# A change to a kernel

A Trainium2 kernel in Tile for eight cores. Each change is traced through the code before it is run; then its result is given, and at the end why.

## The reference

~~~python
import numpy as np
import jax
import jax.numpy as jnp
def _softmax(x, axis=-1):
    return jax.nn.softmax(x, axis=axis)
def _gelu(x):
    return jax.nn.gelu(x, approximate=True)
def _silu(x):
    return jax.nn.silu(x)
def _sigmoid(x):
    return jax.nn.sigmoid(x)
def _layernorm(x, axis=-1, eps=1e-05):
    m = jnp.mean(x, axis=axis, keepdims=True)
    v = jnp.var(x, axis=axis, keepdims=True)
    return (x - m) / jnp.sqrt(v + eps)
def _scatter_add(tgt, idx, src, axis=0):
    return tgt.at[idx].add(src)
def _segment_sum(src, seg, n):
    return jax.ops.segment_sum(src, seg, n)
kernel_name = 'mk_seq_preln_d1_jaxref_r4_f75eec'
def setup_float32(seed: int=0):
    np.random.seed(seed)
    _w = jnp.asarray
    def _L0_attn_setup():
        import jax, jax.numpy as jnp
        import numpy as np
        D_IN = 256
        D_OUT = 256
        key = jax.random.key(0)
        kx, kq, kk, kv = jax.random.split(key, 4)
        x = jax.random.normal(kx, (4, 512, D_IN), dtype=jnp.float32)
        s = 1.0 / np.sqrt(D_IN)
        Wq = jax.random.uniform(kq, (D_IN, D_OUT), jnp.float32, -s, s)
        Wk = jax.random.uniform(kk, (D_IN, D_OUT), jnp.float32, -s, s)
        Wv = jax.random.uniform(kv, (D_IN, D_OUT), jnp.float32, -s, s)
        return {'x': x, 'Wq': Wq, 'Wk': Wk, 'Wv': Wv}
    _L0_attn_in = _L0_attn_setup()
    def _L0_ffn_setup():
        import jax, jax.numpy as jnp
        import numpy as np
        B, S, H = (2, 512, 256)
        E_ROUTED = 8
        TOP_K = 2
        I = 512
        key = jax.random.key(0)
        ks = jax.random.split(key, 9)
        s = 0.02
        return {'x': jax.random.normal(ks[0], (B, S, H), dtype=jnp.float32), 'shared_gate': jax.random.normal(ks[1], (I, H), dtype=jnp.float32) * s, 'shared_up': jax.random.normal(ks[2], (I, H), dtype=jnp.float32) * s, 'shared_down': jax.random.normal(ks[3], (H, I), dtype=jnp.float32) * s, 'gate_w': jax.random.normal(ks[4], (E_ROUTED, H, I), dtype=jnp.float32) * s, 'up_w': jax.random.normal(ks[5], (E_ROUTED, H, I), dtype=jnp.float32) * s, 'down_w': jax.random.normal(ks[6], (E_ROUTED, I, H), dtype=jnp.float32) * s, 'router_w': jax.random.normal(ks[7], (E_ROUTED, H), dtype=jnp.float32) * s, 'routing_bias': jnp.zeros((E_ROUTED,), dtype=jnp.float32)}
    _L0_ffn_in = _L0_ffn_setup()
    _d = {'L0_attn_x': _L0_attn_in['x'], 'L0_attn_Wq': _L0_attn_in['Wq'], 'L0_attn_Wk': _L0_attn_in['Wk'], 'L0_attn_Wv': _L0_attn_in['Wv'], 'L0_ffn_shared_gate': _L0_ffn_in['shared_gate'], 'L0_ffn_shared_up': _L0_ffn_in['shared_up'], 'L0_ffn_shared_down': _L0_ffn_in['shared_down'], 'L0_ffn_gate_w': _L0_ffn_in['gate_w'], 'L0_ffn_up_w': _L0_ffn_in['up_w'], 'L0_ffn_down_w': _L0_ffn_in['down_w'], 'L0_ffn_router_w': _L0_ffn_in['router_w'], 'L0_ffn_routing_bias': _L0_ffn_in['routing_bias']}
    _x0 = _d['L0_attn_x']
    _d['L0_attn_x'] = jax.random.normal(jax.random.fold_in(jax.random.key(0), 1), (8, 512, 256), dtype=_x0.dtype)
    del _x0
    return _d
def reference_float32(L0_attn_x, L0_attn_Wq, L0_attn_Wk, L0_attn_Wv, L0_ffn_shared_gate, L0_ffn_shared_up, L0_ffn_shared_down, L0_ffn_gate_w, L0_ffn_up_w, L0_ffn_down_w, L0_ffn_router_w, L0_ffn_routing_bias):
    def _L0_attn_ref(x, Wq, Wk, Wv):
        import jax, jax.numpy as jnp
        import numpy as np
        D_IN = 256
        D_OUT = 256
        n = x.shape[1]
        q = jnp.einsum('bnd,de->bne', x, Wq)
        k = jnp.einsum('bnd,de->bne', x, Wk)
        v = jnp.einsum('bnd,de->bne', x, Wv)
        scores = jnp.einsum('bqe,bke->bqk', q, k)
        causal = jnp.tril(jnp.ones((n, n), dtype=bool))
        scores = jnp.where(causal, scores, -jnp.inf)
        attn = jax.nn.softmax(scores / jnp.sqrt(jnp.float32(k.shape[-1])), axis=-1)
        return jnp.einsum('bqk,bke->bqe', attn, v)
    def _L0_ffn_ref(x, shared_gate, shared_up, shared_down, gate_w, up_w, down_w, router_w, routing_bias):
        import jax, jax.numpy as jnp
        import numpy as np
        B, S, H = (2, 512, 256)
        E_ROUTED = 8
        TOP_K = 2
        I = 512
        b, s, h = x.shape
        shared = jnp.einsum('bsi,hi->bsh', jax.nn.silu(jnp.einsum('bsh,ih->bsi', x, shared_gate)) * jnp.einsum('bsh,ih->bsi', x, shared_up), shared_down)
        logits = jnp.einsum('bsh,eh->bse', x, router_w) + routing_bias
        probs = jax.nn.sigmoid(logits)
        scores, indices = jax.lax.top_k(probs, TOP_K)
        scores = scores / jnp.sum(scores, axis=-1, keepdims=True)
        t = b * s
        xf = x.reshape(t, h)
        idx = indices.reshape(t, TOP_K)
        sc = scores.reshape(t, TOP_K)
        w = jnp.zeros((t, E_ROUTED), dtype=x.dtype)
        w = w.at[jnp.arange(t)[:, None], idx].add(sc)
        g = jax.nn.silu(jnp.einsum('th,ehi->tei', xf, gate_w))
        u = jnp.einsum('th,ehi->tei', xf, up_w)
        combined = jnp.einsum('tei,eih,te->th', g * u, down_w, w)
        return shared + combined.reshape(b, s, h)
    x = L0_attn_x
    x = x + _L0_attn_ref(_layernorm(x, axis=-1), L0_attn_Wq, L0_attn_Wk, L0_attn_Wv)
    x = x + _L0_ffn_ref(_layernorm(x, axis=-1), L0_ffn_shared_gate, L0_ffn_shared_up, L0_ffn_shared_down, L0_ffn_gate_w, L0_ffn_up_w, L0_ffn_down_w, L0_ffn_router_w, L0_ffn_routing_bias)
    return x
_drawn_inputs = setup_float32
def setup_float32(seed=0):
    import zlib
    import numpy as np
    out = dict(_drawn_inputs(seed))
    spreads = {'L0_ffn_routing_bias': (0.0, 0.8)}
    factors = {'L0_ffn_gate_w': 3.398,
     'L0_ffn_up_w': 3.355,
     'L0_ffn_down_w': 3.355,
     'L0_ffn_router_w': 3.923,
     'L0_ffn_shared_gate': 2.858,
     'L0_ffn_shared_up': 2.692,
     'L0_ffn_shared_down': 2.703}
    for name, (base, spread) in spreads.items():
        noise = np.random.default_rng([zlib.crc32(name.encode()), seed]).standard_normal(out[name].shape)
        drawn = base * np.exp(spread * noise) if base else spread * noise
        out[name] = jnp.asarray(drawn.astype(out[name].dtype))
    for name, factor in factors.items():
        out[name] = (out[name] * factor).astype(out[name].dtype)
    return out
def setup_inputs():
    return {k: jnp.asarray(v).astype(jnp.bfloat16) for k, v in setup_float32(0).items()}
def reference(**inputs):
    out = reference_float32(**{k: v.astype(jnp.float32) for k, v in inputs.items()})
    return jax.tree.map(lambda v: v.astype(jnp.bfloat16), out)
~~~

## The kernel

This version passes the check below.

~~~python
import contextlib
from concourse import bass, dve_ops, mybir
from concourse.libnrt import (
    PhysicalAddress,
    get_dma_mask_from_physical,
    logical_to_physical_core_id,
)
from concourse.masks import make_identity
ALL = ("core_a", "core_b", "hbm")
BF = mybir.dt.bfloat16
F16 = mybir.dt.float16
F32 = mybir.dt.float32
I32 = mybir.dt.int32
U32 = mybir.dt.uint32
ALU = mybir.AluOpType
ACT = mybir.ActivationFunctionType
AX = mybir.AxisListType
ENG = mybir.EngineType
EPS = 1e-5
def input_shard_spec():
    return {"L0_attn_x": (ALL, None, None)}
def kernel(tc, ins, outs):
    nc = tc.nc
    out = outs[0]
    x_d = ins["L0_attn_x"][0].rearrange("(n p) d -> p n d", p=128)
    with contextlib.ExitStack() as es:
        cpool = es.enter_context(tc.sbuf_pool(name="consts", bufs=1))
        wpool = es.enter_context(tc.sbuf_pool(name="weights", bufs=1))
        apool = es.enter_context(tc.sbuf_pool(name="acts", bufs=1))
        tpool = es.enter_context(tc.sbuf_pool(name="tmp", bufs=3))
        psA = es.enter_context(tc.psum_pool(name="psA", bufs=7))
        psR = es.enter_context(tc.psum_pool(name="psR", bufs=1))
        def ps(shape, dt=F32):
            return psA.tile(shape, dt, name="psa", tag="psa")
        x = [apool.tile([128, 2, 256], BF, name=f"x{h}") for h in range(2)]
        nc.sync.dma_start(out=x[0][:], in_=x_d[:, 0:2, :])
        nc.scalar.dma_start(out=x[1][:], in_=x_d[:, 2:4, :])
        wqkv = []
        for i, k in enumerate(("Wq", "Wk", "Wv")):
            t = wpool.tile([128, 2, 256], BF, name=k)
            (nc.scalar if i == 0 else nc.sync).dma_start(out=t[:], in_=ins["L0_attn_" + k].rearrange("(c p) e -> p c e", p=128))
            wqkv.append(t)
        Wq, Wk, Wv = wqkv
        rw = wpool.tile([8, 256], BF, name="rw")
        nc.sync.dma_start(out=rw[:], in_=ins["L0_ffn_router_w"][:, :])
        rb = wpool.tile([1, 8], BF, name="rb")
        nc.sync.dma_start(out=rb[:], in_=ins["L0_ffn_routing_bias"].rearrange("(o e) -> o e", o=1))
        sraw = []
        for k in ("shared_gate", "shared_up"):
            t = wpool.tile([128, 4, 256], BF, name="raw_" + k)
            nc.sync.dma_start(out=t[:], in_=ins["L0_ffn_" + k].rearrange("(c p) h -> p c h", p=128))
            sraw.append(t)
        sdraw = wpool.tile([128, 2, 512], BF, name="raw_sd")
        nc.sync.dma_start(out=sdraw[:], in_=ins["L0_ffn_shared_down"].rearrange("(c p) i -> p c i", p=128))
        gW, uW, dW = [], [], []
        for e in range(8):
            g = wpool.tile([128, 2, 512], BF, name=f"gw{e}")
            u = wpool.tile([128, 2, 512], BF, name=f"uw{e}")
            d = wpool.tile([128, 4, 256], BF, name=f"dw{e}")
            nc.sync.dma_start(out=g[:], in_=ins["L0_ffn_gate_w"][e].rearrange("(c p) i -> p c i", p=128))
            nc.sync.dma_start(out=u[:], in_=ins["L0_ffn_up_w"][e].rearrange("(c p) i -> p c i", p=128))
            nc.sync.dma_start(out=d[:], in_=ins["L0_ffn_down_w"][e].rearrange("(c p) h -> p c h", p=128))
            gW.append(g)
            uW.append(u)
            dW.append(d)
        epsc = cpool.tile([128, 1], F32, name="epsc")
        nc.vector.memset(epsc[:], EPS)
        scr = cpool.tile([128, 1], F32, name="scr")
        warm = cpool.tile([128, 512], BF, name="warm")
        nc.vector.memset(warm[:], 0.0)
        ident = cpool.tile([128, 128], BF, name="ident")
        make_identity(nc, ident[:])
        identh = cpool.tile([128, 128], F16, name="identh")
        nc.gpsimd.tensor_copy(identh[:], ident[:])
        cmask = cpool.tile([128, 128], BF, name="cmask")
        nc.gpsimd.memset(cmask[:], 0.0)
        nc.gpsimd.affine_select(
            out=cmask[:], in_=cmask[:], compare_op=ALU.is_ge, fill=1e30,
            base=0, pattern=[[-1, 128]], channel_multiplier=1,
        )
        mhalf = cpool.tile([128, 2], F32, name="mhalf")
        nc.gpsimd.memset(mhalf[:], -0.5)
        ones = cpool.tile([128, 128], BF, name="ones")
        nc.gpsimd.memset(ones[:], 1.0)
        tri = cpool.tile([128, 128], BF, name="tri")
        nc.gpsimd.affine_select(
            out=tri[:], in_=ones[:], compare_op=ALU.is_gt, fill=0.0,
            base=0, pattern=[[1, 128]], channel_multiplier=-1,
        )
        def iota(name, shape, pattern, dt, base=0, mult=0):
            t = cpool.tile(shape, dt, name=name)
            nc.gpsimd.iota(t[:], pattern=pattern, base=base, channel_multiplier=mult, allow_small_or_imprecise_dtypes=True)
            return t
        iota8 = iota("iota8", [128, 2, 2, 8], [[0, 4], [1, 8]], F32)
        iota2s = iota("iota2s", [128, 512], [[2, 512]], F16)
        iotat = iota("iotat", [128, 256], [[1, 256]], F16)
        slotid = iota("slotid", [128, 4], [[128, 4]], F32, mult=1)
        lowc = cpool.tile([1, 16], F32, name="lowc")
        nc.gpsimd.memset(lowc[:, 0:8], 1.0)
        nc.gpsimd.memset(lowc[:, 8:16], 0.0)
        tidw, wtp, xsp, yp = [], [], [], []
        for h in range(2):
            t = iota(f"tidw{h}", [128, 2, 9], [[128, 2], [0, 9]], F16, mult=1)
            tidw.append(t)
            t = cpool.tile([128, 2, 9], F32, name=f"wtp{h}")
            nc.gpsimd.memset(t[:], 0.0)
            wtp.append(t)
            t = apool.tile([128, 2, 768], BF, name=f"xsp{h}")
            nc.gpsimd.memset(t[:, :, 512:768], 0.0)
            xsp.append(t)
            yp.append(apool.tile([128, 2, 768], BF, name=f"yp{h}"))
        ybuf = []
        for i in range(2):
            t = apool.tile([128, 2, 256], BF, name=f"ybuf{i}")
            nc.gpsimd.memset(t[:], 0.0)
            ybuf.append(t)
        es.enter_context(tc.manual_schedule(engines={ENG.PE, ENG.Activation, ENG.DVE}))
        pw = ps([128, 512])
        for i in range(8):
            nc.tensor.matmul(pw[:], lhsT=warm[:, 0:128], rhs=warm[:], start=True, stop=True, skip_group_check=True)
        Rt = psR.tile([128, 2, 128], F32, name="R", tag="R")
        R = [Rt[:, h, :] for h in range(2)]
        qT = apool.tile([128, 2, 512], BF, name="qT")
        kT = apool.tile([128, 2, 512], BF, name="kT")
        V = [apool.tile([128, 2, 256], BF, name=f"V{h}") for h in range(2)]
        rT = wpool.tile([128, 2, 8], BF, name="rT")
        x2 = [apool.tile([128, 2, 256], F32, name=f"x2{h}") for h in range(2)]
        xh = [apool.tile([128, 2, 256], F16, name=f"xh{h}") for h in range(2)]
        xT = [apool.tile([128, 2, 256], F16, name=f"xT{h}") for h in range(2)]
        sg = wpool.tile([128, 2, 512], BF, name="sg")
        su = wpool.tile([128, 2, 512], BF, name="su")
        sd = wpool.tile([128, 4, 256], BF, name="sd")
        hS = [apool.tile([128, 4, 256], BF, name=f"hS{h}") for h in range(2)]
        yo = [apool.tile([128, 2, 256], BF, name=f"yo{h}") for h in range(2)]
        act_copy, dve_copy = nc.scalar.copy, nc.vector.tensor_copy
        st = [apool.tile([128, 2, 6], F32, name=f"st{h}") for h in range(2)]
        mv = [apool.tile([128, 2, 2], F32, name=f"mv{h}") for h in range(2)]
        rs = [apool.tile([128, 2], F32, name=f"rs{h}") for h in range(2)]
        xn = [apool.tile([128, 2, 256], BF, name=f"xn{h}") for h in range(2)]
        xnT = [apool.tile([128, 2, 256], BF, name=f"xnT{h}") for h in range(2)]
        def ln_stats(h, n):
            nc.vector.bn_stats(st[h][:, n, :], x[h][:, n, :])
            nc.vector.bn_aggr(mv[h][:, n, :], st[h][:, n, :])
        def ln_root(h):
            nc.scalar.activation(rs[h][:], mv[h][:, :, 1], ACT.Sqrt, bias=epsc[:])
        def ln_norm(h):
            nc.vector.reciprocal(rs[h][:], rs[h][:])
            for n in range(2):
                nc.vector.tensor_scalar(out=xn[h][:, n, :], in0=x[h][:, n, :], scalar1=mv[h][:, n, 0:1], scalar2=rs[h][:, n : n + 1],
                                        op0=ALU.subtract, op1=ALU.mult)
        def ln_T(h):
            p = ps([128, 2, 256], BF)
            for n in range(2):
                for c in range(2):
                    nc.tensor.transpose(p[:, c, n * 128 : (n + 1) * 128], xn[h][:, n, c * 128 : (c + 1) * 128], ident[:])
            dve_copy(xnT[h][:], p[:])
        def proj(W, h):
            p = ps([128, 2, 256])
            for e in range(2):
                for c in range(2):
                    if W is Wv:
                        nc.tensor.matmul(p[:, e, :], lhsT=xnT[h][:, c, e * 128 : (e + 1) * 128], rhs=Wv[:, c, :], start=c == 0, stop=c == 1)
                    else:
                        nc.tensor.matmul(p[:, e, :], lhsT=W[:, c, e * 128 : (e + 1) * 128], rhs=xnT[h][:, c, :], start=c == 0, stop=c == 1)
            return p
        def q_evac(p, h, on_act):
            dst = qT[:, :, h * 256 : (h + 1) * 256]
            if on_act:
                nc.scalar.activation(dst, p[:], ACT.Copy, scale=-1.0 / 16)
            else:
                nc.vector.tensor_scalar(out=dst, in0=p[:], scalar1=-1.0 / 16, scalar2=None, op0=ALU.mult)
        S, m, P, rsum, ri, PT = {}, {}, {}, {}, {}, {}
        def scores(i):
            w = (i + 1) * 128
            S[i] = ps([128, 512])
            for e in range(2):
                nc.tensor.matmul(S[i][:, :w], lhsT=qT[:, e, i * 128 : w], rhs=kT[:, e, :w], start=e == 0, stop=False, skip_group_check=True)
            nc.tensor.matmul(S[i][:, i * 128 : w], lhsT=ident[:], rhs=cmask[:], start=False, stop=True, skip_group_check=True)
        def rowmax(i):
            m[i] = tpool.tile([128, 1], F32, name="m")
            nc.vector.tensor_reduce(m[i][:], S[i][:, : (i + 1) * 128], axis=AX.X, op=ALU.min)
        def expo(i):
            w = (i + 1) * 128
            P[i] = tpool.tile([128, 512], BF, name="P")
            rsum[i] = tpool.tile([128, 1], F32, name="rsum")
            nc.scalar.activation(P[i][:, :w], S[i][:, :w], ACT.Exp, bias=m[i][:], scale=-1.0, accum_out=rsum[i][:])
        def p_T(i):
            pt = ps([128, 512], BF)
            for j in range(i + 1):
                nc.tensor.transpose(pt[:, j * 128 : (j + 1) * 128], P[i][:, j * 128 : (j + 1) * 128], ident[:])
            S[i] = pt
        def p_evac(i):
            w = (i + 1) * 128
            PT[i] = tpool.tile([128, 512], BF, name="PT")
            dve_copy(PT[i][:, :w], S[i][:, :w])
            ri[i] = tpool.tile([128, 1], F32, name="ri")
            nc.vector.reciprocal(ri[i][:], rsum[i][:])
        def pv(i):
            o = ps([128, 256])
            for j in range(i + 1):
                nc.tensor.matmul(o[:], lhsT=PT[i][:, j * 128 : (j + 1) * 128], rhs=V[j // 2][:, j % 2, :], start=j == 0, stop=j == i)
            P[i] = o
        st2 = [apool.tile([128, 2, 6], F32, name=f"st2{h}") for h in range(2)]
        mv2 = [apool.tile([128, 2, 2], F32, name=f"mv2{h}") for h in range(2)]
        rs2 = [apool.tile([128, 2], F32, name=f"rs2{h}") for h in range(2)]
        def resid(i):
            h, n = i // 2, i % 2
            nc.vector.scalar_tensor_tensor(out=x2[h][:, n, :], in0=P[i][:], scalar=ri[i][:], in1=x[h][:, n, :], op0=ALU.mult, op1=ALU.add)
            nc.vector.bn_stats(st2[h][:, n, :], x2[h][:, n, :])
            nc.vector.bn_aggr(mv2[h][:, n, :], st2[h][:, n, :])
        def ln2_root(h):
            nc.vector.tensor_scalar(out=rs2[h][:], in0=mv2[h][:, :, 1], scalar1=EPS, scalar2=None, op0=ALU.add)
            nc.gpsimd.tensor_tensor(out=rs2[h][:], in0=rs2[h][:], in1=mhalf[:], op=ALU.pow)
        def ln2_norm(h):
            for n in range(2):
                nc.vector.tensor_scalar(out=xh[h][:, n, :], in0=x2[h][:, n, :], scalar1=mv2[h][:, n, 0:1], scalar2=rs2[h][:, n : n + 1],
                                        op0=ALU.subtract, op1=ALU.mult)
        def ln2_T(h):
            p = ps([128, 2, 256], F16)
            for n in range(2):
                for c in range(2):
                    nc.tensor.transpose(p[:, c, n * 128 : (n + 1) * 128], xh[h][:, n, c * 128 : (c + 1) * 128], identh[:])
            dve_copy(xT[h][:], p[:])
        def logits(h):
            for n in range(2):
                lg = R[h][:, n * 8 : (n + 1) * 8]
                nc.tensor.matmul(lg, lhsT=ones[0:1, :], rhs=rb[:], start=True, stop=False, skip_group_check=True)
                for c in range(2):
                    nc.tensor.matmul(lg, lhsT=xT[h][:, c, n * 128 : (n + 1) * 128], rhs=rT[:, c, :], start=False, stop=c == 1, skip_group_check=True)
            ex[h] = apool.tile([128, 2, 8], F32, name=f"ex{h}")
            nc.scalar.activation(ex[h][:], R[h][:, 0:16].rearrange("p (n e) -> p n e", n=2), ACT.Exp, scale=-1.0)
        ex, mx, og, mif, ci, pos, sm, df, Pd, vals, swt, dds = ({} for _ in range(12))
        def topk(h):
            pr = tpool.tile([128, 2, 8], F32, name="pr")
            nc.vector.tensor_scalar(out=ex[h][:], in0=ex[h][:], scalar1=1.0, scalar2=None, op0=ALU.add)
            nc.vector.reciprocal(pr[:], ex[h][:])
            mx[h] = apool.tile([128, 2, 8], F32, name=f"mx{h}")
            mi = tpool.tile([128, 2, 8], U32, name="mi")
            for n in range(2):
                nc.vector.max(mx[h][:, n, :], pr[:, n, :])
            for n in range(2):
                nc.vector.max_index(mi[:, n, :], mx[h][:, n, :], pr[:, n, :])
            mif = tpool.tile([128, 2, 2], F32, name="mif")
            dve_copy(mif[:], mi[:, :, 0:2])
            og[h] = apool.tile([128, 2, 2, 16], BF, name=f"og{h}")
            mb = mif[:].unsqueeze(3).to_broadcast([128, 2, 2, 8])
            nc.vector.tensor_tensor(out=og[h][:, :, :, 8:16], in0=iota8[:], in1=mb, op=ALU.is_gt)
            nc.vector.tensor_tensor(out=og[h][:, :, :, 0:8], in0=iota8[:], in1=mb, op=ALU.is_equal)
        def ranks(h):
            o = og[h]
            for n in range(2):
                rk = R[h][:, 32 + n * 8 : 40 + n * 8]
                for q in range(4):
                    nc.tensor.matmul(rk, lhsT=ones[:], rhs=o[:, q // 2, q % 2, 8:16], start=q == 0, stop=False, skip_group_check=True)
                if n:
                    for k in range(2):
                        nc.tensor.matmul(rk, lhsT=ones[:], rhs=o[:, 0, k, 0:8], start=False, stop=False, skip_group_check=True)
                for k in range(2):
                    nc.tensor.matmul(rk, lhsT=tri[:], rhs=o[:, n, k, 0:8], start=False, stop=k == 1, skip_group_check=True)
            cnt = R[h][:, 16:32]
            for q in range(4):
                nc.tensor.matmul(cnt, lhsT=ones[:], rhs=o[:, q // 2, q % 2, :], start=q == 0, stop=q == 3, skip_group_check=True)
        def positions(h):
            pm = tpool.tile([128, 2, 2, 8], F32, name="pm")
            rkb = R[h][:, 32:48].rearrange("p (n e) -> p n e", n=2).unsqueeze(2).to_broadcast([128, 2, 2, 8])
            nc.vector.tensor_tensor(out=pm[:], in0=og[h][:, :, :, 0:8], in1=rkb, op=ALU.mult)
            pos = tpool.tile([128, 2, 2], F32, name="pos")
            nc.vector.tensor_reduce(pos[:], pm[:], axis=AX.X, op=ALU.add)
            sm[h] = apool.tile([128, 2], F32, name=f"smp{h}")
            df[h] = apool.tile([128, 2], F32, name=f"dfp{h}")
            nc.vector.scalar_tensor_tensor(out=sm[h][:], in0=pos[:, :, 0], scalar=-1.0, in1=pos[:, :, 1], op0=ALU.mult, op1=ALU.subtract)
            nc.vector.tensor_tensor(out=df[h][:], in0=pos[:, :, 0], in1=pos[:, :, 1], op=ALU.subtract)
            nc.vector.scalar_tensor_tensor(out=df[h][:], in0=df[h][:], scalar=-1.0, in1=df[h][:], op0=ALU.mult, op1=ALU.max)
            dds[h] = []
            for n in range(2):
                dd = tpool.tile([128, 512], F16, name="dd")
                nc.scalar.activation(dd[:], iota2s[:], ACT.Abs, bias=sm[h][:, n : n + 1])
                dds[h].append(dd)
            ci[h] = apool.tile([1, 16], I32, name=f"ci{h}")
            nc.vector.tensor_tensor(out=ci[h][:], in0=R[h][0:1, 16:32], in1=lowc[:], op=ALU.max)
        def onehots(h):
            Pd[h] = apool.tile([128, 2, 512], F16, name=f"Pd{h}")
            for n in range(2):
                nc.vector.tensor_scalar(out=Pd[h][:, n, :], in0=dds[h][n][:], scalar1=df[h][:, n : n + 1], scalar2=None, op0=ALU.is_equal)
        def dispatch(h):
            for c in range(2):
                p = ps([128, 512])
                for n in range(2):
                    nc.tensor.matmul(p[:], lhsT=xh[h][:, n, c * 128 : (c + 1) * 128], rhs=Pd[h][:, n, :], start=n == 0, stop=n == 1)
                (dve_copy if c else act_copy)(xsp[h][:, c, 0:512], p[:])
            why = "counts and prefix sums of 512 one-hot rows, clamped from below on the vector engine"
            _, ns = nc.values_load_multi_w_load_instructions(ci[h][:, 0:8], engines=[ENG.PE, ENG.Activation, ENG.DVE], min_val=1, max_val=256,
                                                             skip_runtime_bounds_check_because=why)
            _, offs = nc.values_load_multi_w_load_instructions(ci[h][:, 8:16], engines=[ENG.DVE, ENG.Pool], min_val=0, max_val=512,
                                                               skip_runtime_bounds_check_because=why)
            vals[h] = (ns, offs)
        def choice_weights(h):
            s2 = tpool.tile([128, 2], F32, name="s2")
            nc.vector.tensor_tensor(out=s2[:], in0=mx[h][:, :, 0], in1=mx[h][:, :, 1], op=ALU.add)
            nc.vector.reciprocal(s2[:], s2[:])
            wk = tpool.tile([128, 2, 2], F32, name="wk")
            nc.vector.tensor_tensor(out=wk[:], in0=mx[h][:, :, 0:2], in1=s2[:].unsqueeze(2).to_broadcast([128, 2, 2]), op=ALU.mult)
            ow = tpool.tile([128, 2, 2, 8], F32, name="ow")
            nc.vector.tensor_tensor(out=ow[:], in0=og[h][:, :, :, 0:8], in1=wk[:].unsqueeze(3).to_broadcast([128, 2, 2, 8]), op=ALU.mult)
            nc.vector.tensor_tensor(out=wtp[h][:, :, 1:9], in0=ow[:, :, 0, :], in1=ow[:, :, 1, :], op=ALU.add)
            nc.vector.tensor_tensor(out=tidw[h][:, :, 1:9], in0=wtp[h][:, :, 1:9], in1=wtp[h][:, :, 0:8], op=ALU.subtract)
            for s in range(4):
                for n in range(2):
                    nc.tensor.matmul(R[h][:, 64 + s * 9 : 73 + s * 9], lhsT=Pd[h][:, n, s * 128 : (s + 1) * 128], rhs=tidw[h][:, n, :],
                                     start=n == 0, stop=n == 1, skip_group_check=True)
        def slot_weights(h):
            ge = tpool.tile([128, 4, 8], F32, name="ge")
            nc.vector.tensor_tensor(out=ge[:], in0=slotid[:].unsqueeze(2).to_broadcast([128, 4, 8]),
                                    in1=R[h][:, 24:32].unsqueeze(1).to_broadcast([128, 4, 8]), op=ALU.is_ge)
            sl = R[h][:, 64:100].rearrange("p (s e) -> p s e", s=4)
            nc.vector.tensor_tensor(out=ge[:], in0=ge[:], in1=sl[:, :, 1:9], op=ALU.mult)
            sw = tpool.tile([128, 4], F32, name="sw")
            nc.vector.tensor_reduce(sw[:], ge[:], axis=AX.X, op=ALU.add)
            tok = tpool.tile([128, 4], F32, name="tok")
            dve_copy(tok[:], sl[:, :, 0])
            swt[h] = apool.tile([128, 4, 256], BF, name=f"Pw{h}")
            for s in range(4):
                nc.vector.tensor_scalar(out=swt[h][:, s, :], in0=iotat[:], scalar1=tok[:, s : s + 1], scalar2=sw[:, s : s + 1],
                                        op0=ALU.is_equal, op1=ALU.mult)
        def shared_T(k, eng):
            if k < 4:
                src, dst, c = sraw[k // 2], (sg, su)[k // 2], k % 2
                p = ps([128, 512], BF)
                for i in range(4):
                    nc.tensor.transpose(p[:, i * 128 : (i + 1) * 128], src[:, i, c * 128 : (c + 1) * 128], ident[:])
                eng(dst[:, c, :], p[:])
            else:
                i2 = k - 4
                p = ps([128, 2, 256], BF)
                for i in range(2):
                    for c in range(2):
                        nc.tensor.transpose(p[:, i, c * 128 : (c + 1) * 128],
                                            sdraw[:, c, (2 * i2 + i) * 128 : (2 * i2 + i + 1) * 128], ident[:])
                eng(sd[:, 2 * i2 : 2 * i2 + 2, :], p[:])
        def shared_up(h, a):
            pg = ps([128, 2, 256])
            pu = ps([128, 2, 256])
            for p, W in ((pg, sg), (pu, su)):
                for b in range(2):
                    it = 2 * a + b
                    for c in range(2):
                        nc.tensor.matmul(p[:, b, :], lhsT=W[:, c, it * 128 : (it + 1) * 128], rhs=xT[h][:, c, :], start=c == 0, stop=c == 1)
            sgt = tpool.tile([128, 2, 256], BF, name="sgt")
            nc.scalar.activation(sgt[:], pg[:], ACT.Silu)
            nc.vector.tensor_tensor(out=hS[h][:, 2 * a : 2 * a + 2, :], in0=sgt[:], in1=pu[:], op=ALU.mult)
        cr = {}
        for eng in (nc.scalar, nc.vector, nc.tensor):
            cr[eng] = tuple(eng.to_reg(v) for v in (1, 2, 256))
        shp = {}
        xsb, hTb = {}, {}
        def dims(eng, *pairs):
            one = cr[eng][0]
            return list(pairs) + [(one, one)] * (4 - len(pairs))
        def shapes(h, e):
            n = vals[h][0][e]
            z = (h * 8 + e) % 4
            pe = nc.tensor.shape_register(z)
            nc.tensor.move_shape([pe], [dims(nc.tensor, (cr[nc.tensor][0], n))])
            one, two, w256 = cr[nc.scalar]
            ai, ao = nc.scalar.shape_register(2 * z), nc.scalar.shape_register(2 * z + 1)
            nc.scalar.move_shape([ai, ao], [dims(nc.scalar, (one, n), (w256, two)), dims(nc.scalar, (one, n), (n, two))])
            one, two, w256 = cr[nc.vector]
            vi, vo = nc.vector.shape_register(2 * z), nc.vector.shape_register(2 * z + 1)
            nc.vector.move_shape([vi, vo], [dims(nc.vector, (one, n), (w256, two)), dims(nc.vector, (one, n * 2))])
            shp[h, e] = (pe, ai, ao, vi, vo)
        def xs_copy(h, e):
            xs = tpool.tile([128, 2, 256], BF, name="xs", bufs=4)
            eng = nc.vector if e == 0 else nc.gpsimd
            eng.tensor_copy(xs[:], xsp[h][:, :, bass.ds(vals[h][1][e], 256)])
            xsb[h, e] = xs
        def gate_up(h, e):
            pe, ai, ao, vi, vo = shp[h, e]
            xs = xsb[h, e]
            hT = tpool.tile([128, 4, 256], BF, name="hT")
            hTb[h, e] = hT
            for a in range(2):
                pg = ps([128, 2, 256])
                pu = ps([128, 2, 256])
                for p, W in ((pg, gW[e]), (pu, uW[e])):
                    for b in range(2):
                        it = 2 * a + b
                        for c in range(2):
                            nc.tensor.matmul(p[:, b, :].shape_from_register(pe), lhsT=W[:, c, it * 128 : (it + 1) * 128],
                                             rhs=xs[:, c, :].shape_from_register(pe), start=c == 0, stop=c == 1, skip_group_check=True)
                sgt = tpool.tile([128, 512], BF, name="sge")
                nc.scalar.activation(sgt[:].rearrange("p (b n) -> p b n", b=2).shape_from_register(ao), pg[:].shape_from_register(ai), ACT.Silu)
                nc.vector.custom_op(dve_ops.TENSOR_MUL_SAT, out=hT[:, 2 * a : 2 * a + 2, :].shape_from_register(vi),
                                    in0=pu[:].shape_from_register(vi), in1=sgt[:].shape_from_register(vo), s0=3.4e38, s1=-3.4e38)
        def down(h, e):
            pe, ai, ao, vi, vo = shp[h, e]
            py = ps([128, 2, 256])
            for c in range(2):
                for it in range(4):
                    nc.tensor.matmul(py[:, c, :].shape_from_register(pe), lhsT=dW[e][:, it, c * 128 : (c + 1) * 128],
                                     rhs=hTb[h, e][:, it, :].shape_from_register(pe), start=it == 0, stop=it == 3, skip_group_check=True)
            yb = ybuf[e % 2]
            nc.scalar.activation(yb[:].shape_from_register(ai), py[:].shape_from_register(ai), ACT.Copy)
            dve_copy(yp[h][:, :, bass.ds(vals[h][1][e], 256)], yb[:])
        om = {}
        def out_shared(h, n):
            o = ps([128, 256])
            for it in range(4):
                nc.tensor.matmul(o[:], lhsT=hS[h][:, it, n * 128 : (n + 1) * 128], rhs=sd[:, it, :], start=it == 0, stop=False)
            om[h, n] = o
        def y_T(h):
            ys = tpool.tile([128, 4, 256], BF, name="ys")
            for a in range(2):
                p = ps([128, 2, 256], BF)
                for b in range(2):
                    for c in range(2):
                        s = 2 * a + b
                        nc.tensor.transpose(p[:, b, c * 128 : (c + 1) * 128], yp[h][:, c, s * 128 : (s + 1) * 128], ident[:])
                (act_copy if a else dve_copy)(ys[:, 2 * a : 2 * a + 2, :], p[:])
            om[h] = ys
        def out_routed(h, n):
            o = om[h, n]
            for s in range(4):
                nc.tensor.matmul(o[:], lhsT=swt[h][:, s, n * 128 : (n + 1) * 128], rhs=om[h][:, s, :], start=False, stop=s == 3)
            nc.vector.tensor_tensor(out=yo[h][:, n, :], in0=o[:], in1=x2[h][:, n, :], op=ALU.add)
        ln_stats(0, 0)
        ln_stats(0, 1)
        ln_root(0)
        ln_stats(1, 0)
        ln_norm(0)
        ln_stats(1, 1)
        ln_root(1)
        nc.scalar.activation(scr[:], epsc[:], ACT.Exp)
        ln_T(0)
        ln_norm(1)
        pq0 = proj(Wq, 0)
        q_evac(pq0, 0, True)
        pk0 = proj(Wk, 0)
        ln_T(1)
        act_copy(kT[:, :, 0:256], pk0[:])
        pq1 = proj(Wq, 1)
        q_evac(pq1, 1, False)
        pk1 = proj(Wk, 1)
        act_copy(kT[:, :, 256:512], pk1[:])
        scores(0)
        scores(1)
        pv0 = proj(Wv, 0)
        rowmax(0)
        expo(0)
        rowmax(1)
        expo(1)
        dve_copy(V[0][:], pv0[:])
        scores(2)
        scores(3)
        p_T(0)
        p_evac(0)
        p_T(1)
        p_evac(1)
        rowmax(2)
        expo(2)
        pv(0)
        pv(1)
        pv1 = proj(Wv, 1)
        act_copy(V[1][:], pv1[:])
        rowmax(3)
        resid(0)
        resid(1)
        ln2_root(0)
        expo(3)
        p_T(2)
        p_evac(2)
        pr_ = ps([128, 2, 8], BF)
        for c in range(2):
            nc.tensor.transpose(pr_[:, c, :], rw[:, c * 128 : (c + 1) * 128], ident[0:8, 0:8])
        act_copy(rT[:], pr_[:])
        p_T(3)
        p_evac(3)
        ln2_norm(0)
        ln2_T(0)
        pv(2)
        logits(0)
        pv(3)
        resid(2)
        topk(0)
        shared_T(0, act_copy)
        ranks(0)
        resid(3)
        ln2_root(1)
        positions(0)
        shared_T(1, act_copy)
        shared_T(2, act_copy)
        ln2_norm(1)
        onehots(0)
        ln2_T(1)
        logits(1)
        dispatch(0)
        shapes(0, 0)
        xs_copy(0, 0)
        shared_T(3, act_copy)
        shared_T(4, dve_copy)
        shared_T(5, dve_copy)
        topk(1)
        shared_up(0, 0)
        ranks(1)
        shared_up(0, 1)
        positions(1)
        gate_up(0, 0)
        for e in range(1, 8):
            shapes(0, e)
            xs_copy(0, e)
            gate_up(0, e)
            down(0, e - 1)
            if e == 1:
                onehots(1)
            elif e == 2:
                choice_weights(0)
            elif e == 3:
                slot_weights(0)
            elif e == 4:
                choice_weights(1)
            elif e == 5:
                slot_weights(1)
            elif e == 6:
                dispatch(1)
                shapes(1, 0)
                xs_copy(1, 0)
        shared_up(1, 0)
        down(0, 7)
        shared_up(1, 1)
        gate_up(1, 0)
        for e in range(1, 8):
            shapes(1, e)
            xs_copy(1, e)
            gate_up(1, e)
            down(1, e - 1)
            if e == 1:
                y_T(0)
            elif e == 2:
                out_shared(0, 0)
                out_routed(0, 0)
            elif e == 3:
                out_shared(0, 1)
                out_routed(0, 1)
        out_shared(1, 0)
        out_shared(1, 1)
        down(1, 7)
        y_T(1)
        out_routed(1, 0)
        out_routed(1, 1)
        recv = [apool.tile([128, 8, 2, 256], BF, name="recv0")] + [apool.tile([128, 8, 256], BF, name=f"recv{i}") for i in (1, 2)]
        dst = out.rearrange("r (n p) d -> p r n d", p=128)
        def send(cc, i):
            sem = cc.sems[i]
            src = yo[0][:] if i == 0 else yo[1][:, i - 1, :]
            rows = dst[:, :, 0:2, :] if i == 0 else dst[:, :, i + 1, :]
            for arm in tc.SwitchCoreId([ENG.Pool, ENG.SP], n=128):
                rank = arm.logical % 8
                base = arm.logical - rank
                if rank:
                    tgt = logical_to_physical_core_id(base)
                    pa = PhysicalAddress.from_phys(tgt)
                    cc.remote_dma(recv[i][:, rank], src, remote_sem=sem, pid=pa.pnc, routing_id=pa.rid,
                                  dma_engine_mask=get_dma_mask_from_physical(int(arm), tgt))
                else:
                    me = int(arm)
                    total = sum(
                        get_dma_mask_from_physical(logical_to_physical_core_id(base + r), me).bit_count() for r in range(1, 8)
                    )
                    nc.sync.dma_start(out=rows[:, 0], in_=src)
                    cc.wait_entry_barrier(synchronizes=[recv[i][:]])
                    cc.wait_inc(sem, total, acquire=[recv[i][:]])
                    for n in range(2 if i == 0 else 1):
                        piece, got = (rows[:, 1:8, n, :], recv[i][:, 1:8, n, :]) if i == 0 else (rows[:, 1:8], recv[i][:, 1:8])
                        nc.sync.dma_start(out=piece, in_=got)
        with tc.collective(replica_groups=[list(range(8))], shared_outs=[r[:] for r in recv], sems=3) as cc:
            for i in range(3):
                send(cc, i)
~~~

## The check

Each version is built for the chip and then run in the instruction-level simulator with its race detector on. The run must end, and the outputs must be finite and agree with the reference within bounds. A version can fail by a data race, a semaphore race, a deadlock, NaN or inf, wrong values, a read of memory that it has not written, or a refusal by the build. The simulator fills memory that was never written with NaN and refuses most reads of bytes that still belong to an earlier tile. Tile gives a tile its slot at its first write; tiles of one tag take their slots in the order in which the code first writes them, while other ready work may be reordered; a deadlock over slots is found when the kernel is built.

## Change 1, to the kernel above

~~~diff
--- before.py
+++ after.py
@@ -115,9 +115,10 @@
             nc.gpsimd.memset(t[:], 0.0)
             ybuf.append(t)
         es.enter_context(tc.manual_schedule(engines={ENG.PE, ENG.Activation, ENG.DVE}))
-        pw = ps([128, 512])
-        for i in range(8):
-            nc.tensor.matmul(pw[:], lhsT=warm[:, 0:128], rhs=warm[:], start=True, stop=True, skip_group_check=True)
+        def warm_up(k, w=256):
+            pw = ps([128, 512])
+            for i in range(k):
+                nc.tensor.matmul(pw[:, :w], lhsT=warm[:, 0:128], rhs=warm[:, :w], start=True, stop=True, skip_group_check=True)
         Rt = psR.tile([128, 2, 128], F32, name="R", tag="R")
         R = [Rt[:, h, :] for h in range(2)]
         qT = apool.tile([128, 2, 512], BF, name="qT")
@@ -189,10 +190,11 @@
             for j in range(i + 1):
                 nc.tensor.transpose(pt[:, j * 128 : (j + 1) * 128], P[i][:, j * 128 : (j + 1) * 128], ident[:])
             S[i] = pt
-        def p_evac(i):
+        def p_evac(i, eng):
             w = (i + 1) * 128
             PT[i] = tpool.tile([128, 512], BF, name="PT")
-            dve_copy(PT[i][:, :w], S[i][:, :w])
+            eng(PT[i][:, :w], S[i][:, :w])
+        def p_sum(i):
             ri[i] = tpool.tile([128, 1], F32, name="ri")
             nc.vector.reciprocal(ri[i][:], rsum[i][:])
         def pv(i):
@@ -206,8 +208,12 @@
         def resid(i):
             h, n = i // 2, i % 2
             nc.vector.scalar_tensor_tensor(out=x2[h][:, n, :], in0=P[i][:], scalar=ri[i][:], in1=x[h][:, n, :], op0=ALU.mult, op1=ALU.add)
+        def ln2_stats(i):
+            h, n = i // 2, i % 2
             nc.vector.bn_stats(st2[h][:, n, :], x2[h][:, n, :])
-            nc.vector.bn_aggr(mv2[h][:, n, :], st2[h][:, n, :])
+        def ln2_aggr(h):
+            for n in range(2):
+                nc.vector.bn_aggr(mv2[h][:, n, :], st2[h][:, n, :])
         def ln2_root(h):
             nc.vector.tensor_scalar(out=rs2[h][:], in0=mv2[h][:, :, 1], scalar1=EPS, scalar2=None, op0=ALU.add)
             nc.gpsimd.tensor_tensor(out=rs2[h][:], in0=rs2[h][:], in1=mhalf[:], op=ALU.pow)
@@ -215,6 +221,11 @@
             for n in range(2):
                 nc.vector.tensor_scalar(out=xh[h][:, n, :], in0=x2[h][:, n, :], scalar1=mv2[h][:, n, 0:1], scalar2=rs2[h][:, n : n + 1],
                                         op0=ALU.subtract, op1=ALU.mult)
+        def ln2_norm_act(h):
+            nm = tpool.tile([128, 2], F32, name="nm")
+            nc.vector.scalar_tensor_tensor(out=nm[:], in0=mv2[h][:, :, 0], scalar=-1.0, in1=rs2[h][:], op0=ALU.mult, op1=ALU.mult)
+            for n in range(2):
+                nc.scalar.activation(xh[h][:, n, :], x2[h][:, n, :], ACT.Identity, bias=nm[:, n : n + 1], scale=rs2[h][:, n : n + 1])
         def ln2_T(h):
             p = ps([128, 2, 256], F16)
             for n in range(2):
@@ -229,7 +240,7 @@
                     nc.tensor.matmul(lg, lhsT=xT[h][:, c, n * 128 : (n + 1) * 128], rhs=rT[:, c, :], start=False, stop=c == 1, skip_group_check=True)
             ex[h] = apool.tile([128, 2, 8], F32, name=f"ex{h}")
             nc.scalar.activation(ex[h][:], R[h][:, 0:16].rearrange("p (n e) -> p n e", n=2), ACT.Exp, scale=-1.0)
-        ex, mx, og, mif, ci, pos, sm, df, Pd, vals, swt, dds = ({} for _ in range(12))
+        ex, mx, og, mif, ci, pos, sm, df, Pd, vals, swt, dds, sl, sws, ges, s2s = ({} for _ in range(16))
         def topk(h):
             pr = tpool.tile([128, 2, 8], F32, name="pr")
             nc.vector.tensor_scalar(out=ex[h][:], in0=ex[h][:], scalar1=1.0, scalar2=None, op0=ALU.add)
@@ -238,10 +249,14 @@
             mi = tpool.tile([128, 2, 8], U32, name="mi")
             for n in range(2):
                 nc.vector.max(mx[h][:, n, :], pr[:, n, :])
+            s2 = apool.tile([128, 2], F32, name=f"s2{h}")
+            nc.vector.tensor_tensor(out=s2[:], in0=mx[h][:, :, 0], in1=mx[h][:, :, 1], op=ALU.add)
+            s2s[h] = s2
             for n in range(2):
                 nc.vector.max_index(mi[:, n, :], mx[h][:, n, :], pr[:, n, :])
             mif = tpool.tile([128, 2, 2], F32, name="mif")
             dve_copy(mif[:], mi[:, :, 0:2])
+            nc.vector.reciprocal(s2[:], s2[:])
             og[h] = apool.tile([128, 2, 2, 16], BF, name=f"og{h}")
             mb = mif[:].unsqueeze(3).to_broadcast([128, 2, 2, 8])
             nc.vector.tensor_tensor(out=og[h][:, :, :, 8:16], in0=iota8[:], in1=mb, op=ALU.is_gt)
@@ -278,6 +293,9 @@
                 dds[h].append(dd)
             ci[h] = apool.tile([1, 16], I32, name=f"ci{h}")
             nc.vector.tensor_tensor(out=ci[h][:], in0=R[h][0:1, 16:32], in1=lowc[:], op=ALU.max)
+            ges[h] = apool.tile([128, 4, 8], F32, name=f"ge{h}")
+            nc.vector.tensor_tensor(out=ges[h][:], in0=slotid[:].unsqueeze(2).to_broadcast([128, 4, 8]),
+                                    in1=R[h][:, 24:32].unsqueeze(1).to_broadcast([128, 4, 8]), op=ALU.is_ge)
         def onehots(h):
             Pd[h] = apool.tile([128, 2, 512], F16, name=f"Pd{h}")
             for n in range(2):
@@ -295,33 +313,28 @@
                                                                skip_runtime_bounds_check_because=why)
             vals[h] = (ns, offs)
         def choice_weights(h):
-            s2 = tpool.tile([128, 2], F32, name="s2")
-            nc.vector.tensor_tensor(out=s2[:], in0=mx[h][:, :, 0], in1=mx[h][:, :, 1], op=ALU.add)
-            nc.vector.reciprocal(s2[:], s2[:])
             wk = tpool.tile([128, 2, 2], F32, name="wk")
-            nc.vector.tensor_tensor(out=wk[:], in0=mx[h][:, :, 0:2], in1=s2[:].unsqueeze(2).to_broadcast([128, 2, 2]), op=ALU.mult)
+            nc.gpsimd.tensor_tensor(out=wk[:], in0=mx[h][:, :, 0:2], in1=s2s[h][:].unsqueeze(2).to_broadcast([128, 2, 2]), op=ALU.mult)
             ow = tpool.tile([128, 2, 2, 8], F32, name="ow")
-            nc.vector.tensor_tensor(out=ow[:], in0=og[h][:, :, :, 0:8], in1=wk[:].unsqueeze(3).to_broadcast([128, 2, 2, 8]), op=ALU.mult)
-            nc.vector.tensor_tensor(out=wtp[h][:, :, 1:9], in0=ow[:, :, 0, :], in1=ow[:, :, 1, :], op=ALU.add)
-            nc.vector.tensor_tensor(out=tidw[h][:, :, 1:9], in0=wtp[h][:, :, 1:9], in1=wtp[h][:, :, 0:8], op=ALU.subtract)
+            nc.gpsimd.tensor_tensor(out=ow[:], in0=og[h][:, :, :, 0:8], in1=wk[:].unsqueeze(3).to_broadcast([128, 2, 2, 8]), op=ALU.mult)
+            nc.gpsimd.tensor_tensor(out=wtp[h][:, :, 1:9], in0=ow[:, :, 0, :], in1=ow[:, :, 1, :], op=ALU.add)
+            nc.gpsimd.tensor_tensor(out=tidw[h][:, :, 1:9], in0=wtp[h][:, :, 1:9], in1=wtp[h][:, :, 0:8], op=ALU.subtract)
+        def slot_info(h):
             for s in range(4):
                 for n in range(2):
                     nc.tensor.matmul(R[h][:, 64 + s * 9 : 73 + s * 9], lhsT=Pd[h][:, n, s * 128 : (s + 1) * 128], rhs=tidw[h][:, n, :],
                                      start=n == 0, stop=n == 1, skip_group_check=True)
-        def slot_weights(h):
-            ge = tpool.tile([128, 4, 8], F32, name="ge")
-            nc.vector.tensor_tensor(out=ge[:], in0=slotid[:].unsqueeze(2).to_broadcast([128, 4, 8]),
-                                    in1=R[h][:, 24:32].unsqueeze(1).to_broadcast([128, 4, 8]), op=ALU.is_ge)
-            sl = R[h][:, 64:100].rearrange("p (s e) -> p s e", s=4)
-            nc.vector.tensor_tensor(out=ge[:], in0=ge[:], in1=sl[:, :, 1:9], op=ALU.mult)
+            sl[h] = apool.tile([128, 4, 9], F32, name=f"sl{h}")
+            dve_copy(sl[h][:], R[h][:, 64:100].rearrange("p (s e) -> p s e", s=4))
+            ge = ges[h]
+            nc.gpsimd.tensor_tensor(out=ge[:], in0=ge[:], in1=sl[h][:, :, 1:9], op=ALU.mult)
             sw = tpool.tile([128, 4], F32, name="sw")
             nc.vector.tensor_reduce(sw[:], ge[:], axis=AX.X, op=ALU.add)
-            tok = tpool.tile([128, 4], F32, name="tok")
-            dve_copy(tok[:], sl[:, :, 0])
             swt[h] = apool.tile([128, 4, 256], BF, name=f"Pw{h}")
-            for s in range(4):
-                nc.vector.tensor_scalar(out=swt[h][:, s, :], in0=iotat[:], scalar1=tok[:, s : s + 1], scalar2=sw[:, s : s + 1],
-                                        op0=ALU.is_equal, op1=ALU.mult)
+            sws[h] = sw
+        def slot_weights(h, s):
+            nc.vector.tensor_scalar(out=swt[h][:, s, :], in0=iotat[:], scalar1=sl[h][:, s, 0:1], scalar2=sws[h][:, s : s + 1],
+                                    op0=ALU.is_equal, op1=ALU.mult)
         def shared_T(k, eng):
             if k < 4:
                 src, dst, c = sraw[k // 2], (sg, su)[k // 2], k % 2
@@ -358,7 +371,7 @@
             return list(pairs) + [(one, one)] * (4 - len(pairs))
         def shapes(h, e):
             n = vals[h][0][e]
-            z = (h * 8 + e) % 4
+            z = h * 8 + e
             pe = nc.tensor.shape_register(z)
             nc.tensor.move_shape([pe], [dims(nc.tensor, (cr[nc.tensor][0], n))])
             one, two, w256 = cr[nc.scalar]
@@ -369,7 +382,7 @@
             nc.vector.move_shape([vi, vo], [dims(nc.vector, (one, n), (w256, two)), dims(nc.vector, (one, n * 2))])
             shp[h, e] = (pe, ai, ao, vi, vo)
         def xs_copy(h, e):
-            xs = tpool.tile([128, 2, 256], BF, name="xs", bufs=4)
+            xs = tpool.tile([128, 2, 256], BF, name="xs", bufs=8)
             eng = nc.vector if e == 0 else nc.gpsimd
             eng.tensor_copy(xs[:], xsp[h][:, :, bass.ds(vals[h][1][e], 256)])
             xsb[h, e] = xs
@@ -422,6 +435,7 @@
             for s in range(4):
                 nc.tensor.matmul(o[:], lhsT=swt[h][:, s, n * 128 : (n + 1) * 128], rhs=om[h][:, s, :], start=False, stop=s == 3)
             nc.vector.tensor_tensor(out=yo[h][:, n, :], in0=o[:], in1=x2[h][:, n, :], op=ALU.add)
+        warm_up(8, 512)
         ln_stats(0, 0)
         ln_stats(0, 1)
         ln_root(0)
@@ -430,13 +444,16 @@
         ln_stats(1, 1)
         ln_root(1)
         nc.scalar.activation(scr[:], epsc[:], ACT.Exp)
+        warm_up(3)
         ln_T(0)
+        warm_up(5)
         ln_norm(1)
         pq0 = proj(Wq, 0)
         q_evac(pq0, 0, True)
         pk0 = proj(Wk, 0)
         ln_T(1)
         act_copy(kT[:, :, 0:256], pk0[:])
+        warm_up(3)
         pq1 = proj(Wq, 1)
         q_evac(pq1, 1, False)
         pk1 = proj(Wk, 1)
@@ -450,59 +467,70 @@
         expo(1)
         dve_copy(V[0][:], pv0[:])
         scores(2)
+        p_T(0)
         scores(3)
-        p_T(0)
-        p_evac(0)
         p_T(1)
-        p_evac(1)
-        rowmax(2)
-        expo(2)
+        p_evac(0, dve_copy)
+        p_evac(1, dve_copy)
+        p_sum(0)
+        p_sum(1)
         pv(0)
         pv(1)
         pv1 = proj(Wv, 1)
         act_copy(V[1][:], pv1[:])
+        rowmax(2)
+        expo(2)
+        resid(0)
+        ln2_stats(0)
+        resid(1)
+        ln2_stats(1)
+        ln2_aggr(0)
+        ln2_root(0)
+        p_T(2)
+        p_evac(2, act_copy)
         rowmax(3)
-        resid(0)
-        resid(1)
-        ln2_root(0)
         expo(3)
-        p_T(2)
-        p_evac(2)
+        p_sum(2)
         pr_ = ps([128, 2, 8], BF)
         for c in range(2):
             nc.tensor.transpose(pr_[:, c, :], rw[:, c * 128 : (c + 1) * 128], ident[0:8, 0:8])
         act_copy(rT[:], pr_[:])
+        pv(2)
         p_T(3)
-        p_evac(3)
+        p_evac(3, act_copy)
+        p_sum(3)
+        shared_T(0, act_copy)
         ln2_norm(0)
         ln2_T(0)
-        pv(2)
+        resid(2)
+        pv(3)
+        shared_T(1, act_copy)
         logits(0)
-        pv(3)
-        resid(2)
+        ln2_stats(2)
+        resid(3)
         topk(0)
-        shared_T(0, act_copy)
+        shared_T(2, act_copy)
+        shared_T(3, act_copy)
         ranks(0)
-        resid(3)
+        ln2_stats(3)
+        ln2_aggr(1)
         ln2_root(1)
         positions(0)
-        shared_T(1, act_copy)
-        shared_T(2, act_copy)
-        ln2_norm(1)
+        ln2_norm_act(1)
         onehots(0)
+        shared_T(4, act_copy)
+        shared_T(5, act_copy)
+        dispatch(0)
         ln2_T(1)
         logits(1)
-        dispatch(0)
+        nc.scalar.activation(scr[:], epsc[:], ACT.Silu)
         shapes(0, 0)
         xs_copy(0, 0)
-        shared_T(3, act_copy)
-        shared_T(4, dve_copy)
-        shared_T(5, dve_copy)
+        shared_up(0, 0)
+        shared_up(0, 1)
         topk(1)
-        shared_up(0, 0)
         ranks(1)
-        shared_up(0, 1)
-        positions(1)
+        choice_weights(0)
         gate_up(0, 0)
         for e in range(1, 8):
             shapes(0, e)
@@ -510,19 +538,19 @@
             gate_up(0, e)
             down(0, e - 1)
             if e == 1:
+                positions(1)
+            elif e == 2:
                 onehots(1)
-            elif e == 2:
-                choice_weights(0)
+                slot_info(0)
+                choice_weights(1)
             elif e == 3:
-                slot_weights(0)
-            elif e == 4:
-                choice_weights(1)
-            elif e == 5:
-                slot_weights(1)
-            elif e == 6:
                 dispatch(1)
                 shapes(1, 0)
                 xs_copy(1, 0)
+            elif e == 5:
+                slot_info(1)
+            if e >= 4:
+                slot_weights(0, e - 4)
         shared_up(1, 0)
         down(0, 7)
         shared_up(1, 1)
@@ -540,6 +568,8 @@
             elif e == 3:
                 out_shared(0, 1)
                 out_routed(0, 1)
+            if e >= 4:
+                slot_weights(1, e - 4)
         out_shared(1, 0)
         out_shared(1, 1)
         down(1, 7)
~~~

### Trace

1. The hunks in order, without judgement.
   - `warm_up(k, w)` replaces the inline `pw` loop. It is called at the program start and three more times, each call taking one `psa` tile.
   - `p_evac` takes an engine, and the `ri` reciprocal moves into `p_sum`.
   - `resid` is split into `resid`, `ln2_stats` and `ln2_aggr`.
   - `ln2_norm_act` is new: tag `nm`, ScalarE writing `xh[1]`.
   - Four more dicts appear. `topk` now makes `s2{h}`, and `positions` makes `ge{h}` from R columns 24:32.
   - `choice_weights` goes to GpSimd. `slot_info` takes the R 64:100 matmuls, a copy `sl{h}`, the `ge` product and `sw`. `slot_weights(h, s)` writes one slice.
   - Shape registers use `z = h * 8 + e`, and `xs` gets 8 slots.
   - The schedule is reordered. `dispatch(1)`, `shapes(1, 0)` and `xs_copy(1, 0)` move from e==6 to e==3.

2. Dict count and names. `ex, mx, og, mif, ci, pos, sm, df, Pd, vals, swt, dds` is 12, and `sl, sws, ges, s2s` makes 16, which matches `range(16)`. The tile names `s20`, `ge0` and `sl0` collide with nothing in their pool, where `st20`, `rs20` and `x20` differ. The old local `sl` is gone from every function.

3. Do the `psa` slots (7) deadlock? PE, ACT and DVE run in code order, so the live count at each first write decides.
   - `warm_up` tiles are never read and are free after their matmuls.
   - `scores(0)`, `scores(1)`, `pv0`: three live.
   - `scores(2)`, `p_T(0)`, `scores(3)`, `p_T(1)`: S2, pt0, S3, pt1, four live. S0, S1 and pv0 were freed by `expo(0)`, `expo(1)` and the V[0] copy, all earlier in the code.
   - After `p_evac(0..1)`, S2 and S3 remain. `pv(0)`, `pv(1)` and `pv1` make five live.
   - `expo(2)`, `resid(0)` and `resid(1)` leave S3 before `p_T(2)`.
   - `pv(2)` then `p_T(3)`, `shared_T(0)`, `ln2_T(0)`: at most three live, because `resid(2)` is the next release of o2.
   - `pv(3)` with `shared_T(1)`: two.
   - The expert loops hold pg/pu pairs and py, and the end holds two `om` tiles plus py.
   The maximum is five, below 7, and every release precedes in code the write that needs it. No cycle.

4. The attention reorder. `p_T(i)` rebinds `S[i]` to the transposed tile. `rowmax(i)` and `expo(i)` must precede it: `p_T(0)` comes after `expo(0)`, `p_T(2)` after `expo(2)`, `p_T(3)` after `expo(3)`. `p_sum(i)` reads `rsum[i]` after `expo(i)`, and `resid(i)` reads `ri[i]` after `p_sum(i)` for all four. With three slots, the fourth tiles reuse the first ones:
   - `m[3]` and `P[3]` follow `expo(0)` and `p_T(0)`.
   - `rsum[3]` follows `p_sum(0)`.
   - `PT[3]` follows `pv(0)`.
   - `ri[3]` follows `resid(0)`.
   All of those come earlier. `p_evac(2, act_copy)` reads bf16 PSUM and writes SBUF, and ScalarE may do both. `pv(2)` needs `V[1]`, copied before `rowmax(2)`.

5. Layer norm 2. `ln2_aggr(0)` follows `ln2_stats(0)` and `ln2_stats(1)`; `ln2_aggr(1)` follows `ln2_stats(2)` and `ln2_stats(3)`. In `ln2_norm_act(1)`, `nm` = -mean·rstd reads `rs2` after the GpSimd `pow`, a tile dependency. `ACT.Identity` then gives x2·rstd − mean·rstd, which equals the old formula. Per-partition bias and scale are legal operands of the activation by the Trainium skill's ScalarE page. `xh[1]` is whole before `ln2_T(1)` and `dispatch(1)`.

6. shared_T and shared_up. k = 0..5 each occur once and all precede `shared_up(0, 0)`, so `sg`, `su` and `sd` are complete. `rT` is copied before `logits(0)`.

7. R bank. Does a `start=True` of one group spoil another in the same bank? The Trainium skill's PSUM page says that bits are cleared over the whole bank and data is not. Each group here (logits n, rank n, counts, slot s) runs from start to stop contiguously on PE, so no open group loses its bits. Reads by ACT and DVE beside PE writes to one bank are ordered by Tile's bank tracking. `ge{h}` reads 24:32 inside `positions(h)`, after `ranks(h)` wrote 16:32. The later start flags do not touch those bytes.

8. GpSimd operands. `wk`, `ow`, `wtp` and `tidw` work on `mx`, `s2`, `og`, `wk`, all SBUF. The `ge` product now takes `sl[h]`, an SBUF copy, so GpSimd never meets PSUM. Each result is read on the same partitions. Arithmetic dtypes are float; a bf16 input with an f32 one is converted as elementwise work. `s2` has its sum before `max_index` and its reciprocal after `mif`, both on DVE and before `choice_weights`.

9. Routing order by trips.
   - `choice_weights(0)` precedes `gate_up(0, 0)`, and `slot_info(0)` at e==2 reads `tidw[0]` and `Pd[0]`.
   - `positions(1)` at e==1, `onehots(1)` and `choice_weights(1)` at e==2, `dispatch(1)` at e==3, `slot_info(1)` at e==5.
   - `slot_weights(0, s)` gets s = 0, 1, 2, 3 at e = 4..7. `out_routed(0, 0)` is in the next loop. `slot_weights(1, s)` fills s = 0..3 in the second loop, before `out_routed(1, 0)`.
   - `dd` has three slots for four tiles. The fourth, in `positions(1)`, comes after `onehots(0)`. Tag `sw` has two tiles for three slots.

10. Does `shapes(1, 0)` at e==3 clobber a shape in use? With `% 4`, z would be 0 and `shapes(0, 4)` would rewrite it before `gate_up(1, 0)`. With `h * 8 + e`, z = 8 is used once. Largest indices: PE 15, ACT and DVE 31. Whether the builder has 32 shape registers per engine is not printed, and the Trainium skill does not say. Likewise DVE holds more loaded values at once: at e==3, four `ns` and five `offs` of h=0, sixteen of h=1 and three constants, about 28. The register limit is not printed either. Both stay open and small.

11. xs slots. The write order is (0,0), (0,1), (0,2), (0,3), (1,0), (0,4)..(0,7), (1,1).. The ninth, (0,7), needs a release, and (0,0) was finished by `gate_up(0, 0)`. Tile (1,0) stays until `gate_up(1, 0)`, leaving seven slots. Pool's (0,4) comes after DVE's (1,0), which waits on `dispatch(1)` alone; PE reaches it after `gate_up(0, 3)` and `down(0, 2)`, none of which needs (0,4). The DVE reduce to `sw` waits for Pool's `ge` product, which waits only for an earlier DVE copy. No cycle. Space grows by about 4 KiB to roughly 171 KiB per partition, under 208.

12. `yp`, `ybuf` and the sends are untouched: `down(h, e)` still runs in e order, so each 256-wide write is overwritten by the next expert from its offset. The dummy `Silu` reads the set `epsc` and writes `scr`, which nothing reads.

13. Weighing. No fault was found. The riskiest new thing is the early `shapes(1, 0)`/`xs_copy(1, 0)`, closed by `z = h * 8 + e` and `bufs=8`. What remains is an unseen register limit at build. The forecast is a pass.

Verdict before the run: it passes the check (chance of passing: 85 in 100).

### Result

The version passed the check.

## Why change 1 passed

A near version gave wrong values:

~~~text
AssertionError: relative error 1.786072e-01 > 2e-2
assert 0.1786072120933579 < 0.02
~~~

From that version to this one:

~~~diff
--- before.py
+++ after.py
@@ -372,5 +372,5 @@
         def shapes(h, e):
             n = vals[h][0][e]
-            z = (h * 8 + e) % 4
+            z = h * 8 + e
             pe = nc.tensor.shape_register(z)
             nc.tensor.move_shape([pe], [dims(nc.tensor, (cr[nc.tensor][0], n))])
~~~

The place most likely to break is the set of shape registers behind `shp[1, 0]`. The change moves `shapes(1, 0)` to the e == 3 trip, so four first-half calls, `shapes(0, 4)` to `shapes(0, 7)`, now run between it and the point where `gate_up(1, 0)` and `down(1, 0)` read those registers. With `z = h * 8 + e`, the index for (1, 0) is 8 and no other call uses it.

The near version has `z = (h * 8 + e) % 4`. There (1, 0) gets z = 0, and so does (0, 4). `shapes(0, 4)` then puts expert 4's first-half row count into registers that `gate_up(1, 0)` and `down(1, 0)` still read. Where that count is the smaller one, rows of expert 0's second half are not computed, and `ybuf[0]` supplies older finite columns. This fits `relative error 1.786072e-01 > 2e-2`. The message names no expert, so which rows were lost is not shown, but the two versions differ only in this line, and index 0 is the only one that it makes two live shapes share.

In the kernel before the change, `% 4` was safe because `shapes(1, 0)` ran at e == 6. Only `shapes(0, 7)`, with z = 3, came before `gate_up(1, 0)`, and `shapes(1, 4)` came after `down(1, 0)`.

The deciding rule comes from the code: a shape register keeps only its last `move_shape`, and operands read it when they run.

The trace in hindsight. Step 10 decided it: it named `shapes(0, 4)` rewriting z = 0 before `gate_up(1, 0)`, and the near version's failure agrees. The recount gives PE index 15 and ACT and DVE index 31 at most, and (0, 7) is the ninth `xs` tile, as step 11 says. Step 10 left two doubts on limits that are not printed: the number of shape registers and of loaded values on DVE. The pass settles both for this build; it shows nothing about a chip, where the version was not run.

To carry over. When a change moves a shape-register write earlier, list every later write to the same index up to the last instruction that reads it, and check that the list is empty; a modulus above the number of shapes alive is not enough, since the near version has three alive at `shapes(0, 4)` and a modulus of 4.
